# A change to a kernel

A Trainium2 kernel in raw Bass. Each change is traced through the code before it is run; then its result is given, and at the end why.

## The inputs

From the reference program:

~~~python
kernel_name = 'mk_decoder_preln_d1_seqx_r4_d495e4'
~~~

The reference program's inputs, by name, type and shape:

~~~text
x: float32 [2, 1024, 256]
ctx_1024: float32 [2, 154, 256]
fside_Bx16xSxS2_0: float32 [2, 16, 1024, 154]
mask_Bx16xSxS2_bk1: bool [2, 16, 1024, 154]
L0_attn_w_qkv: float32 [256, 768]
L0_attn_w_out: float32 [512, 256]
L0_attn_alpha: float32 [16]
L0_attn_beta: float32 [16]
L0_xattn_Wq: float32 [256, 1024]
L0_xattn_bq: float32 [1024]
L0_xattn_Wk: float32 [256, 1024]
L0_xattn_bk: float32 [1024]
L0_xattn_Wv: float32 [256, 1024]
L0_xattn_bv: float32 [1024]
L0_xattn_Wo: float32 [1024, 256]
L0_xattn_bo: float32 [256]
L0_ffn_gate_w: float32 [8, 256]
L0_ffn_gate_b: float32 [8]
L0_ffn_w1: float32 [8, 256, 352]
L0_ffn_b1: float32 [8, 352]
L0_ffn_w3: float32 [8, 256, 352]
L0_ffn_b3: float32 [8, 352]
L0_ffn_w2: float32 [8, 352, 256]
L0_ffn_b2: float32 [8, 256]
L0_ffn_sw1: float32 [256, 352]
L0_ffn_sb1: float32 [352]
L0_ffn_sw3: float32 [256, 352]
L0_ffn_sb3: float32 [352]
L0_ffn_sw2: float32 [352, 256]
L0_ffn_sb2: float32 [256]
~~~

## The kernel

This version passes the check below. Parts that the changes do not touch are left out, as marked.

~~~python
from collections import namedtuple
from contextlib import ExitStack
import numpy as np
import concourse.bass as bass
from concourse import mybir
ALU = mybir.AluOpType
ACT = mybir.ActivationFunctionType
AX = mybir.AxisListType
F32 = mybir.dt.float32
U8 = mybir.dt.uint8
I32 = mybir.dt.int32
U32 = mybir.dt.uint32
P = 128
B = 2
S = 1024
D = 256
N = B * S
NT = N // P
NCH = 4
# ... lines 20 to 24 left out
NE = 8
F = 352
MT = [(0, 128), (128, 128), (256, 96)]
# ... lines 28 to 36 stand in the diff
NA = 10
ADDS = []
for _s in range(NS):
    if _s not in MIXED:
        ADDS.append((_s, 0))
    elif MIXED.index(_s) % 2:
# ... lines 43 to 50 stand in the diff
    def __init__(self, sem, events):
        self.sem = sem
        self.at = {event: n + 1 for n, event in enumerate(events)}
        self.count = 0
    def __getitem__(self, event):
        return self.at[event]
    def next(self, event):
        self.count += 1
        assert self.at[event] == self.count, (event, self.count)
        return self.sem, 1
class Steps:
    def __init__(self, sem):
        self.sem = sem
        self.count = 0
    def next(self):
        self.count += 1
        return self.sem, 1
# ... lines 68 to 71 left out
    def wait_ge(self, sem, n):
        if n > self.past.get(id(sem), 0):
            self.engine.wait_ge(sem, n)
            self.past[id(sem)] = n
Use = namedtuple("Use", "i e empty filled drained")
class Banks:
# ... lines 78 to 83 left out
    def fill(self, key, i, back):
        e, empty = self.given[i]
# ... lines 86 to 89 left out
    def take(self, key, drains=1):
        i = self.turn % 8
        self.turn += 1
        self.drains[i] += drains
        return self.fill(key, i, i)
# ... lines 95 to 108 left out
TRIOS = [(0, 3), (3, 6), (6, 8)]
ORDER = [2 * j + r for lo, hi in TRIOS for r in range(2) for j in range(lo, hi)]
CROSSED = [ORDER[i ^ (i // 4 % 2)] for i in range(H)]
PHI = [("k", 0), ("k", 1), ("q", 0), ("q", 1)]
PHK = [("k", 0), ("k", 1)]
# ... lines 114 to 122 stand in the diff
    return v.rearrange("(a n) -> a n", a=1).broadcast_to([P, n])
def per_token(v):
    return v.rearrange("p (t a) -> p t a", a=1).broadcast_to([P, 4, NE])
def per_expert(v):
    return v.rearrange("p (a n) -> p a n", a=1).broadcast_to([P, 4, NE])
def by_slot(v, n):
    return v.rearrange("p (s a) -> p s a", a=1).broadcast_to([P, n, NE])
def by_end(v, n):
    return v.rearrange("p (a n) -> p a n", a=1).broadcast_to([P, n, NE])
def decoder(nc, A, xs, out):
    with ExitStack() as ctx:
        def sb(name, shape, dt=F32):
            return ctx.enter_context(nc.sbuf_tensor(name, shape, dt))
        def sem(name):
            return ctx.enter_context(nc.semaphore(name))
        def signal(name, events):
            return Signal(sem(name), events)
        pb = ctx.enter_context(nc.psum_tensor("pb", [P, 8, 512], F32))
        full = [sem(f"full{i}") for i in range(8)]
        free = [sem(f"free{i}") for i in range(8)]
        bank = Banks()
        x = sb("x", [P, NT, D])
        ident = sb("ident", [P, P])
# ... lines 146 to 163 left out
        mx = sb("mx", [P, 4, 4, H])
        gw = sb("gw", [P, 2, 32])
# ... lines 166 to 172 stand in the diff
        tokid = sb("tokid", [P, NT, 4], I32)
        b13 = sb("b13", [P, 2, 3])
        sw1 = sb("sw1", [P, 2, F])
        sw3 = sb("sw3", [P, 2, F])
        sw2 = sb("sw2", [P, 3, D])
        hA0 = sb("hA0", [P, 256])
        hZ = sb("hZ", [P, 3, 256])
        lg = sb("lg", [P, 4, NE])
        ga = sb("ga", [P, 4, NE])
# ... lines 182 to 189 left out
        nti = sb("nti", [P, NE], I32)
        ntf = sb("ntf", [P, NE])
# ... lines 192 to 204 stand in the diff
        vr = [KV[:, a:a + 256].rearrange("p (g n) -> p g n", g=4) for a in (3488, 4768)]
        eb = KV[:, 0:NE * 704]
        ebM = KV[:, NE * 704:(NE + 2) * 704].rearrange("p (g n) -> p g n", g=2)
# ... lines 208 to 215 left out
        ew2 = R3[:, 0:NE * 768]
        wout = sb("wout", [P, 4, D])
# ... lines 218 to 220 left out
        R2 = sb("R2", [P, 7168])
# ... lines 222 to 226 left out
        xsl = R2[:, 0:NR * D].rearrange("p (s r n) -> p s r n", s=NR, r=4)
        xsw = R2[:, 2048:2048 + 4 * NS].rearrange("p (s n) -> p s n", s=NS)
        xsT = R2[:, 2192:2704].rearrange("p (s k r b) -> p s k r b", s=2, r=4, k=2)
        sA = R2[:, 2704:3408].rearrange("p (s n) -> p s n", s=2)
# ... lines 231 to 240 stand in the diff
        kvb = R1[:, 2048:3072].rearrange("p (k n) -> p k n", k=2)
        runs = [R1[:, a:a + 4096].rearrange("p (w j n) -> p w j n", w=2, j=4) for a in (3072, 8192)]
        tmps = [R1[:, 7168:8192], R2[:, 1024:2048]]
# ... lines 244 to 246 left out
        att = [R1[:, a:a + 2464].rearrange("p (h k) -> p h k", h=H) for a in (4576, 2048, 7040)]
        wts = [KV[:, 5024:7584], R1[:, 9504:12064]]
# ... lines 249 to 263 stand in the diff
        in_cst = sem("in_cst")
        in_bv = sem("in_bv")
        in_x = [sem(f"in_x{c}") for c in range(NCH)]
# ... lines 267 to 273 left out
        in_sm = sem("in_sm")
        in_fs = [sem(f"in_fs{s}") for s in range(2)]
        in_mk = [sem(f"in_mk{s}") for s in range(2)]
        in_ew = sem("in_ew")
        in_ew2 = sem("in_ew2")
# ... lines 279 to 284 stand in the diff
        base_out3 = sem("base_out3")
# ... lines 286 to 312 left out
        xsb = signal("xsb", range(NCH))
        gatexp = signal("gatexp", range(NCH))
        gated = signal("gated", range(NCH))
# ... lines 316 to 323 stand in the diff
        copied = signal("copied", range(NX))
# ... lines 325 to 330 stand in the diff
        def spent(kc):
# ... lines 332 to 335 left out
        def _(e):
            w = Waits(e)
            def turned(k, c):
                for h in range(2):
# ... lines 340 to 344 left out
                    w.wait_ge(free[u.e], u.empty)
# ... lines 346 to 408 left out
            def divided(c):
                quarters = [bank.take(("div", c, t)) for t in range(4)]
# ... lines 411 to 492 left out
            def product(u8, hf):
# ... lines 494 to 499 left out
                for n in range(8):
                    u, to = uses[n // 2], 64 * (n % 2 ^ n // 4)
                    w.wait_ge(free[u.e], u.empty)
                    e.matmul(pb[to:to + 64, u.i, 0:256], vm[b][:, 8 * hf + n, :], turned_in(n), start=True, stop=False)
                for g in range(2):
                    for r in (0, 2, 1, 3):
                        u, to = uses[2 * g + r // 2], 64 * (r % 2 ^ g)
# ... lines 507 to 645 left out
            place(3)
# ... lines 647 to 656 stand in the diff
                for q in range(2):
                    u = bank.take(("hid", s, q))
                    w.wait_ge(free[u.e], u.empty)
                    for k in range(2):
                        ins = e.matmul(pb[:, u.i, 0:F], xsT[:, s % 2, k, :, :].rearrange("p r b -> p (r b)"),
                                       ew13[:, bass.ds(w_reg[s] * 1408 + q * 704 + k * F, F)],
# ... lines 663 to 678 stand in the diff
                w.wait_ge(hsilu.sem, hsilu[s])
                w.wait_ge(free[u.e], u.empty)
                for m, (lo, mw) in enumerate(MT):
                    ins = e.transpose(pb[0:mw, u.i, m * P:(m + 1) * P], sZ[:, s % 2, lo:lo + mw], ident[:, :])
                ins.then_inc(full[u.i], 1)
            def results(s):
# ... lines 685 to 687 left out
                w.wait_ge(in_ew2, 272)
                w.wait_ge(unit.sem, unit[0])
                w.wait_ge(free[u.e], u.empty)
                for m, mw in enumerate(HT):
                    ins = e.matmul(pb[:, u.i, 0:D], sT[0:mw, s % 2, m, :],
# ... lines 693 to 708 stand in the diff
                if s == 0:
# ... lines 710 to 722 left out
                if s - 2 in MIXED:
# ... lines 724 to 729 stand in the diff
            def turned(k, c):
# ... lines 731 to 735 left out
                for h in range(2):
                    u = bank["xnT", k, c, h]
                    w.wait_ge(full[u.i], u.filled)
                    e.copy(xnT[:, r, h, :], pb[:, u.i, :]).then_inc(free[u.i], 1)
            def normalise(k, c):
                n = NORMS.index((k, c))
                if n >= 2:
                    d = bank[("xnT", *NORMS[n - 2], 1)]
                    w.wait_ge(full[d.i], d.filled)
                    w.wait_ge(to_xs, 128 * sum(kc[0] == 3 for kc in NORMS[:n - 1]))
# ... lines 746 to 916 left out
            def silu(s):
                w.wait_ge(hmul.sem, hmul[s])
                e.activation(sZ[:, s % 2, :], sZ[:, s % 2, :], ACT.Silu).then_inc(*hsilu.next(s))
            def hidden_turned(s):
# ... lines 921 to 923 left out
                    w.wait_ge(full[d.i], d.filled)
# ... lines 925 to 975 stand in the diff
                    shared_silu(3, 1)
                if s < NS:
# ... lines 978 to 980 left out
                if s == 0:
# ... lines 982 to 996 stand in the diff
            w = Waits(e)
            def stats(k, c, lo=0, hi=4):
# ... lines 999 to 1015 left out
            def normalise(k, c):
                n = NORMS.index((k, c))
                if n >= 2:
                    d = bank[("xnT", *NORMS[n - 2], 1)]
                    w.wait_ge(full[d.i], d.filled)
                    w.wait_ge(to_xs, 128 * sum(kc[0] == 3 for kc in NORMS[:n - 1]))
# ... lines 1022 to 1040 left out
                e.tensor_scalar(dec2[:, :, :], dec2[:, :, :], 1.0, None, ALU.add).then_inc(*decay.next("add"))
                w.wait_ge(decay.sem, decay["add"])
# ... lines 1043 to 1124 left out
            def scores(t, groups=range(3)):
# ... lines 1126 to 1133 left out
                for g in groups:
                    lo, hi = TRIOS[g]
# ... lines 1136 to 1187 left out
            def step(op, *args, **kw):
                w.wait_ge(chain.sem, chain.count)
                op(*args, **kw).then_inc(*chain.next())
# ... lines 1191 to 1194 left out
            def gate(c, amid=None):
# ... lines 1196 to 1227 left out
                w.wait_ge(chain.sem, chain.count)
                e.tensor_tensor(gt[:, :, :], o1[:, 4 * c:4 * c + 4, :], o2[:, 4 * c:4 * c + 4, :], ALU.add
                                ).then_inc(*gated.next(c))
            def place(c):
# ... lines 1232 to 1237 left out
                         ALU.add)
                p4 = pb[:, u.i, 0:32].rearrange("p (t n) -> p t n", t=4)
# ... lines 1240 to 1246 stand in the diff
                w.wait_ge(chain.sem, chain.count)
                e.tensor_copy(pos[:, c, :, :], posf[:, :, :]).then_inc(*placed.next(c))
# ... lines 1249 to 1321 left out
            for u8 in range(1, NU):
# ... lines 1323 to 1369 left out
                if u8 in (2, 4, 6):
# ... lines 1371 to 1380 stand in the diff
            stats(3, 3, 0, 2)
# ... lines 1382 to 1384 left out
            n_e = cnt[:, 4, :]
# ... lines 1386 to 1407 left out
            w.wait_ge(chain.sem, chain.count)
            e.tensor_copy(sei[:, :, 0:NA], seA).then_inc(*slots.next("early"))
            shared_out(2, 1)
            logits(3)
            gate(3, lambda: shared_act(3, 0))
# ... lines 1413 to 1429 stand in the diff
                step(e.tensor_tensor_scan, end[:, :], ones[:, 0:NE], ntf[:, :], 0.0, ALU.mult, ALU.add)
                step(e.tensor_scalar, end[:, :], end[:, :], float(NF - NA), None, ALU.min)
# ... lines 1432 to 1437 left out
            def late_slots():
# ... lines 1439 to 1445 left out
                step(e.tensor_tensor, ntf2[:, 0:m], se[:, 0, 1:m + 1], se[:, 0, 0:m], ALU.is_gt)
                step(e.scalar_tensor_tensor, out=need[:, NA + 1:NF], in0=ntf2[:, 0:m], scalar=16.0,
# ... lines 1448 to 1474 stand in the diff
                f = FULL.index(s)
                w.wait_ge(slots.sem, slots["early" if f < NA else "late"])
                b_reg[s] = e.value_load(sei[0:1, 0, f:f + 1], min_val=0, max_val=NE - 1)
            def hidden(s):
# ... lines 1479 to 1491 left out
                w.wait_ge(free[v.i], v.drained)
# ... lines 1493 to 1499 stand in the diff
                    u = bank["hid", s, q]
# ... lines 1501 to 1506 left out
                e.tensor_tensor(sZ[:, i2, :], sZ[:, i2, :], sA[:, i2, :], ALU.mult).then_inc(*hmul.next(s))
            def results(s):
                u = bank["y", s]
# ... lines 1510 to 1522 stand in the diff
            for s in range(NS + 2):
                if s + 1 < NS:
# ... lines 1525 to 1536 left out
                    late_jumps()
# ... lines 1538 to 1546 stand in the diff
        def _(e):
# ... lines 1548 to 1556 left out
            def rooting(k, c):
# ... lines 1558 to 1564 left out
                e.tensor_tensor(sd_, var, cst[:, 0:1].broadcast_to([P, 4]), ALU.add).then_inc(*rooted.next(((k, c), 0)))
                e.tensor_tensor(nm_, mean, cst[:, 2:3].broadcast_to([P, 4]), ALU.mult).then_inc(*rooted.next(((k, c), 1)))
                w.wait_ge(rooted.sem, rooted[(k, c), 0])
                e.tensor_tensor(rs_, sd_, cst[:, 1:2].broadcast_to([P, 4]), ALU.pow).then_inc(*rooted.next(((k, c), 2)))
                w.wait_ge(rooted.sem, rooted[(k, c), 2])
                e.tensor_tensor(nm_, nm_, rs_, ALU.mult).then_inc(*rooted.next(((k, c), 3)))
            def scale(t):
                a4 = t % 4
                w.wait_ge(summed.sem, summed[t])
                w.wait_ge(zeroed.sem, zeroed[f"pad{t % 2}"])
# ... lines 1575 to 1586 left out
            def scatter_rows(c, k, i):
                e.indirect_dma_start(
                    out=xs, out_offset=bass.IndirectOffsetOnAxis(ap=pos[:, c, k, i:i + 1].bitcast(U32), axis=0),
                    in_=xn[:, NORMS.index((3, c)) % 2, i, :], in_offset=None).then_inc(to_xs, 16)
            def second_weights(c):
                w.wait_ge(to_xs, 128 * c + 64)
                w.wait_ge(in_sm, 224)
                b2 = NORMS.index((3, c)) % 2
                e.tensor_copy(xn[:, b2, :, D + 1:D + 3].bitcast(I32), tokid[:, 4 * c:4 * c + 4, 2:4])
                e.tensor_copy(xn[:, b2, :, D + 3], wsel[:, 1, :]).then_inc(*second.next(c))
# ... lines 1597 to 1602 stand in the diff
                if between is not None:
# ... lines 1604 to 1607 left out
            def add_sb2(c):
                w.wait_ge(in_sm, 224)
# ... lines 1610 to 1659 left out
            w.wait_ge(to_xs, 128 * 2)
# ... lines 1661 to 1669 left out
            w.wait_ge(to_xs, 128 * 3)
# ... lines 1671 to 1673 left out
            w.wait_ge(base_out, 80)
# ... lines 1675 to 1680 stand in the diff
                if follows:
                    f = FULL.index(s)
                    w.wait_ge(slots.sem, slots["early" if f < NA else "late"])
# ... lines 1684 to 1692 left out
                if k or FULL.index(s) >= NA:
                    w.wait_ge(base_out3, 16)
# ... lines 1695 to 1704 stand in the diff
            xv = A["x"].rearrange("b (t p) d -> p (b t) d", p=P)
# ... lines 1706 to 1728 left out
            e.dma_start(wout[:, :, :], A["L0_attn_w_out"].rearrange("(k p) n -> p k n", p=P)).then_inc(in_wout, 16)
# ... lines 1730 to 1733 left out
            e.dma_start(boB[:, :], rows(A["L0_xattn_bo"], D)).then_inc(in_wo, 16)
            e.dma_start(bvT[:, :], A["bvT"]).then_inc(in_bv, 16)
            e.dma_start(gw[:, :, :], A["gateT"]).then_inc(in_sm, 16)
# ... lines 1737 to 1743 stand in the diff
            e.dma_start(sw1[:, :, :], A["L0_ffn_sw1"].rearrange("(k p) n -> p k n", p=P)).then_inc(in_sm, 16)
            e.dma_start(sw3[:, :, :], A["L0_ffn_sw3"].rearrange("(k p) n -> p k n", p=P)).then_inc(in_sm, 16)
            e.dma_start(sw2[:, 0:2, :], A["L0_ffn_sw2"][0:256].rearrange("(k p) n -> p k n", p=P)).then_inc(in_sm, 16)
# ... lines 1747 to 1753 stand in the diff
            def fetch_w13(lo, hi):
                for ex in range(lo, hi):
                    for q, wm in enumerate(("L0_ffn_w1", "L0_ffn_w3")):
                        e.dma_start(ew13[:, ex * 1408 + q * 704:ex * 1408 + q * 704 + 704].rearrange(
                            "p (k n) -> p k n", k=2), A[wm][ex].rearrange("(k p) n -> p k n", p=P)).then_inc(in_ew, 16)
            def fetch_w2():
                for ex in range(NE):
                    e.dma_start(ew2[:, ex * 768:ex * 768 + 512].rearrange("p (k n) -> p k n", k=2),
                                A["L0_ffn_w2"][ex, 0:256].rearrange("(k p) n -> p k n", p=P)).then_inc(in_ew2, 16)
                    e.dma_start(ew2[0:96, ex * 768 + 512:ex * 768 + 768], A["L0_ffn_w2"][ex, 256:352]
                                ).then_inc(in_ew2, 16)
                e.dma_start(ew2[96:97, :].rearrange("a (e n) -> a e n", e=NE)[:, :, 512:768],
                            A["L0_ffn_b2"].rearrange("(a e) n -> a e n", a=1)).then_inc(in_ew2, 16)
            def fetch_eb(lo, hi):
                e.dma_start(eb[:, lo * 704:hi * 704], A["ebias"][:, lo * 704:hi * 704].broadcast_to(
                    [P, (hi - lo) * 704])).then_inc(in_ew, 16)
            def base(c, to):
                d = bank["so", c, 1, 1]
                w.wait_ge(free[d.i], d.drained)
                e.dma_start(out[c * CT:c * CT + CT, :].rearrange("(t p) d -> p t d", p=P),
                            x[:, 4 * c:4 * c + 4, :]).then_inc(to, 16)
# ... lines 1775 to 1802 stand in the diff
                        e.dma_start(out[lo:hi, :], A["x"].rearrange("b s d -> (b s) d")[0:hi - lo, :]
                                    ).then_inc(base_out, 16)
# ... lines 1805 to 1826 left out
            w.wait_ge(to_xs, 128 * 3)
            w.wait_ge(slots.sem, slots["early"])
# ... lines 1829 to 1832 left out
            for s in range(NR, NA):
                read(s)
                if s == NR:
# ... lines 1836 to 1845 stand in the diff
                w.wait_ge(to_out[a % 2], added(a))
def layout(inputs):
# ... lines 1848 to 1876 left out
    o["selT"] = np.tile(sel.transpose(2, 1, 0), (4, 1, 1))
# ... lines 1878 to 1884 stand in the diff
    o["tokid"] = np.ascontiguousarray(np.stack([tok, tok, tok + N, tok], axis=2))
    pad = np.zeros((ZROWS - 2 * N, XW), np.float32)
# ... lines 1887 to 1895 left out
def kernel(**inputs):
# ... lines 1897 to 1904 left out
    xs = nc.dram_tensor("xs_dram", (XROWS, XW), F32, kind="Internal").ap()
# ... lines 1906 to 1908 left out
~~~

## The check

Each version is built for the chip and then run in the instruction-level simulator with its race detector on. The run must end, and the outputs must be finite and agree with the reference within bounds. A version can fail by a data race, a semaphore race, a deadlock, NaN or inf, wrong values, a read of memory that it has not written, or a refusal by the build. The simulator fills memory that was never written with NaN and refuses most reads of bytes that still belong to an earlier tile.

## Change 1, to the kernel above

~~~diff
--- before.py
+++ after.py
@@ -28,9 +28,11 @@
 HT = [128, 128, 97]
 BIG = 3.0e38
 RG = 17 * P
-NF = 2 * N // P
-MIXED = (14, 16, 22, 24)
+NF = 28
+MIXED = (11, 14, 17, 20, 23, 26)
 NX = len(MIXED)
+NQ = 4 * NX
+NY = 8
 NS = NF + NX
 FULL = [s for s in range(NS) if s not in MIXED]
 XW = D + 4
@@ -43,8 +45,11 @@
         _pair = MIXED[MIXED.index(_s) - 1], _s
         ADDS += [(m, k) for k in (1, 2) for m in _pair]
 ADD = {sk: a for a, sk in enumerate(ADDS)}
-XROWS = NE * RG + 2 * NX * P
-ZROWS = 2 * N + NE * P + 2 * NX * P
+IDLE = 2 * P
+XROWS = NE * RG + IDLE + NQ * 32
+BLANK = 2048
+ZROWS = 2 * N + BLANK
+FETCH = {(5, 0): 0, (7, 0): 1, (10, 0): 2, (13, 0): 3, (11, 2): 4, (19, 0): 5}
 NU = NT // 2
 NR = 8
 class Signal:
@@ -114,9 +119,9 @@
 SPLIT = [(1, 0), (3, 3)]
 SHARED = [(c, half) for c in range(NCH) for half in range(2)]
 def rows_read(s):
-    return 16 * sum(8 if r in MIXED else 4 for r in range(s % NR, s + 1, NR))
+    return 64 * sum(r not in MIXED for r in range(s % NR, s + 1, NR))
 def meta_read(s):
-    return 16 * sum(2 if r in MIXED else 1 for r in range(s % NR, s + 1, NR))
+    return 16 * sum(r not in MIXED for r in range(s % NR, s + 1, NR))
 def heads_of(t):
     return [(0, 8), (8, H)] if t in (0, 14) else [(0, H)]
 def rows(v, n):
@@ -166,7 +171,10 @@
         gl = sb("gl", [P, P])
         gbB = sb("gbB", [P, NE])
         iot = sb("iot", [P, NE])
-        eoff = sb("eoff", [P, NE])
+        places = sb("places", [P, NE + 5])
+        eoff = places[:, 0:NE]
+        quarter = places[:, NE:NE + 4]
+        inner = places[:, NE + 4:NE + 5]
         slot = sb("slot", [P, NF])
         pace = sb("pace", [P, NF])
         need = sb("need", [P, NF], I32)
@@ -192,13 +200,13 @@
         end = sb("end", [P, NE])
         early = sb("early", [P, NE])
         ntf2 = sb("ntf2", [P, NF - NA])
-        n64 = sb("n64", [P, NE])
+        n32 = sb("n32", [P, NE])
         late = sb("late", [P, NE])
         whole = sb("whole", [P, NE])
         jump = sb("jump", [P, NE])
         sei = sb("sei", [P, 2, NF], I32)
-        hei = sb("hei", [P, 2, 2 * NX], I32)
-        prow = sb("prow", [P, NE], I32)
+        hei = sb("hei", [P, NQ], I32)
+        fetched = sb("fetched", [P, 2, NX], I32)
         KV = sb("KV", [P, NE * 960])
         kT = KV[:, 0:2464].rearrange("p (b j n) -> p b j n", b=B, j=8)
         vm = [KV[:, a:a + 1024].rearrange("p (h n) -> p h n", h=H) for a in (2464, 3744)]
@@ -231,10 +239,12 @@
         sZ = R2[:, 3408:4112].rearrange("p (s n) -> p s n", s=2)
         sT = R2[:, 4112:4880].rearrange("p (s m q) -> p s m q", s=2, m=3)
         cmp_ = R2[:, 4880:4880 + (NF - NA) * NE].rearrange("p (s n) -> p s n", s=NF - NA)
-        cmpH = R2[:, 5056:5056 + 2 * NX * NE].rearrange("p (s n) -> p s n", s=2 * NX)
-        se = R2[:, 5120:5120 + 2 * (NF - NA)].rearrange("p (i s) -> p i s", i=2)
-        seH = R2[:, 5168:5168 + 4 * NX].rearrange("p (i s) -> p i s", i=2)
-        sM = R2[:, 5248:5248 + D * NX].rearrange("p (i n) -> p i n", i=NX)
+        se = R2[:, 5024:5024 + 2 * (NF - NA)].rearrange("p (i s) -> p i s", i=2)
+        seH = R2[:, 5064:5064 + 2 * NQ].rearrange("p (i s) -> p i s", i=2)
+        cmpH = R2[:, 5120:5120 + NQ * NE].rearrange("p (s n) -> p s n", s=NQ)
+        seQ = R2[:, 5312:5312 + 2 * NX].rearrange("p (i s) -> p i s", i=2)
+        xgk = R2[:, 6912:7168]
+        sM = R2[:, 5376:5376 + D * NX].rearrange("p (i n) -> p i n", i=NX)
         R1 = sb("R1", [P, 12288])
         qb = R1[:, 0:1024].rearrange("p (k n) -> p k n", k=2)
         kb = R1[:, 1024:2048].rearrange("p (k n) -> p k n", k=2)
@@ -249,15 +259,20 @@
         cmpA = R1[:, 12064:12064 + NA * NE].rearrange("p (s n) -> p s n", s=NA)
         seA = R1[:, 12192:12192 + 2 * NA].rearrange("p (i s) -> p i s", i=2)
         ew13 = R1[:, 0:NE * 1408]
-        sY = R1[:, 11264:12288].rearrange("p (s n) -> p s n", s=4)
         xf = x[:, :, :].rearrange("p t d -> p (t d)")
         xnf = xn[:, :, :, :].rearrange("p b i n -> p (b i n)")
         xnTf = xnT[:, :, :, :].rearrange("p r k n -> p (r k n)")
         wqf = wq[:, :, :].rearrange("p k n -> p (k n)")
         wof = wo[:, :, :].rearrange("p j n -> p (j n)")
+        wutf = wout[:, :, :].rearrange("p j n -> p (j n)")
+        sY = [R1[:, a:a + D] for a in range(11264, 12288, D)] + [v[:, a:a + D] for v, a in (
+            (wof, 1536), (wof, 1792), (xf, 3584), (xf, 3840))]
         mw13 = [[v[:, a:a + 1408].rearrange("p (q k n) -> p q k n", q=2, k=2) for v, a in sides]
-                for sides in (((xf, 0), (xf, 1408)), ((wqf, 0), (wof, 0)))]
-        mw2 = [[v[:, a:a + 768].rearrange("p (m n) -> p m n", m=3) for a in (0, 768)] for v in (xnf, xnTf)]
+                for sides in (((wqf, 0), (xnf, 0), (xnTf, 0)), ((xf, 0), (xf, 1408), (xnTf, 1408)))]
+        mw2 = [[v[:, 0:768].rearrange("p (m n) -> p m n", m=3) for v in sides]
+               for sides in ((wof, wof[:, 768:1536], sw2[:, :, :].rearrange("p m n -> p (m n)")),
+                             (xf[:, 2816:3584], wutf, hZ[:, :, :].rearrange("p m n -> p (m n)")))]
+        xg = xnf[:, 1408:1408 + 2 * XW].rearrange("p (g n) -> p g n", g=2)
         in_id = sem("in_id")
         in_ctx = sem("in_ctx")
         in_bqk = sem("in_bqk")
@@ -279,6 +294,8 @@
         in_row = [sem(f"in_row{i}") for i in range(NR)]
         in_meta = [sem(f"in_meta{i}") for i in range(NR)]
         in_bias = [sem(f"in_bias{g}") for g in range(2)]
+        in_mrow = [sem(f"in_mrow{g}") for g in range(2)]
+        in_mw2 = [sem(f"in_mw2{g}") for g in range(2)]
         to_xs = sem("to_xs")
         pad_xs = sem("pad_xs")
         base_out = sem("base_out")
@@ -316,8 +333,7 @@
         placed = signal("placed", range(NCH))
         second = signal("second", range(NCH))
         chain = Steps(sem("chain"))
-        prows = signal("prows", [0])
-        slots = signal("slots", ["early", "late", "halves"])
+        slots = signal("slots", ["early", "late", "quarters", "fetched"])
         hBs = signal("hBs", [(half, m) for half in range(2) for m in range(3)])
         hAs = signal("hAs", [(c, h, m) for c, h in SHARED if c != 2 for m in range(3)])
         hZs = signal("hZs", [(c, h, m) for c, h in SHARED for m in range(3)])
@@ -325,6 +341,7 @@
         hmul = signal("hmul", range(NS))
         hsilu = signal("hsilu", range(NS))
         rowsT = signal("rowsT", range(NS))
+        noted = signal("noted", MIXED)
         unit = signal("unit", [0])
         def added(a):
             return 16 * (a // 2 + 1)
@@ -647,10 +664,20 @@
             w_reg = {}
             def expert(s):
                 if s in MIXED:
+                    n = 4 * MIXED.index(s)
+                    w.wait_ge(slots.sem, slots["quarters"])
+                    w_reg[s] = e.value_load(hei[0:1, n:n + 1], min_val=0, max_val=NE - 1)
                     return
                 f = FULL.index(s)
                 w.wait_ge(slots.sem, slots["early" if f < NA else "late"])
                 w_reg[s] = e.value_load(sei[0:1, 0, f:f + 1], min_val=0, max_val=NE - 1)
+            def rows_mixed(s):
+                u = bank.take(("xg", s))
+                w.wait_ge(noted.sem, noted[s])
+                w.wait_ge(free[u.e], u.empty)
+                for k in range(2):
+                    ins = e.transpose(pb[:, u.i, k * P:(k + 1) * P], xgk[:, k * P:(k + 1) * P], ident[:, :])
+                ins.then_inc(full[u.i], 1)
             def hidden(s):
                 w.wait_ge(rowsT.sem, rowsT[s])
                 w.wait_ge(in_ew, 304)
@@ -663,16 +690,19 @@
                                        start=(k == 0), stop=(k == 1))
                     ins.then_inc(full[u.i], 1)
             def hidden_mixed(s):
-                g = MIXED.index(s) % 2
+                i = MIXED.index(s)
                 w.wait_ge(rowsT.sem, rowsT[s])
-                w.wait_ge(copied.sem, copied[MIXED.index(s)])
+                w.wait_ge(in_ew, 304)
+                w.wait_ge(copied.sem, copied[i])
                 for q in range(2):
                     u = bank.take(("hid", s, q))
                     w.wait_ge(free[u.e], u.empty)
                     for k in range(2):
-                        for h in range(2):
-                            ins = e.matmul(pb[64 * h:64 * h + 64, u.i, 0:F], xsT[:, s % 2, k, 2 * h:2 * h + 2, :].rearrange("p r b -> p (r b)"),
-                                           mw13[g][h][:, q, k, :], start=(k == 0), stop=(k == 1))
+                        e.matmul(pb[0:32, u.i, 0:F], xsT[:, s % 2, k, 0, :],
+                                 ew13[:, bass.ds(w_reg[s] * 1408 + q * 704 + k * F, F)], start=(k == 0), stop=(k == 1))
+                        for h in range(1, 4):
+                            ins = e.matmul(pb[32 * h:32 * h + 32, u.i, 0:F], xsT[:, s % 2, k, h, :],
+                                           mw13[i % 2][h - 1][:, q, k, :], start=(k == 0), stop=(k == 1))
                     ins.then_inc(full[u.i], 1)
             def hidden_turned(s):
                 u = bank.take(("hT", s))
@@ -693,16 +723,20 @@
                                    ew2[0:mw, bass.ds(w_reg[s] * 768 + m * D, D)], start=(m == 0), stop=(m == 2))
                 ins.then_inc(full[u.i], 1)
             def results_mixed(s):
-                g = MIXED.index(s) % 2
+                i = MIXED.index(s)
                 u = bank.take(("y", s))
                 d = bank["hT", s]
                 w.wait_ge(free[d.i], d.drained)
+                w.wait_ge(in_ew2, 272)
+                w.wait_ge(in_mw2[i % 2], 96 * (i // 2 + 1))
                 w.wait_ge(unit.sem, unit[0])
                 w.wait_ge(free[u.e], u.empty)
                 for m, mw in enumerate(HT):
-                    for h in range(2):
-                        ins = e.matmul(pb[64 * h:64 * h + 64, u.i, 0:D], sT[0:mw, s % 2, m, 64 * h:64 * h + 64],
-                                       mw2[g][h][0:mw, m, :], start=(m == 0), stop=(m == 2))
+                    e.matmul(pb[0:32, u.i, 0:D], sT[0:mw, s % 2, m, 0:32],
+                             ew2[0:mw, bass.ds(w_reg[s] * 768 + m * D, D)], start=(m == 0), stop=(m == 2))
+                    for h in range(1, 4):
+                        ins = e.matmul(pb[32 * h:32 * h + 32, u.i, 0:D], sT[0:mw, s % 2, m, 32 * h:32 * h + 32],
+                                       mw2[i % 2][h - 1][0:mw, m, :], start=(m == 0), stop=(m == 2))
                 ins.then_inc(full[u.i], 1)
             shared_out(3, 0)
             for s in range(NS + 2):
@@ -724,6 +758,8 @@
                     results_mixed(s - 2)
                 elif s >= 2 and s != NS:
                     results(s - 2)
+                if s + 2 in MIXED:
+                    rows_mixed(s + 2)
         @block.scalar
         def _(e):
             w = Waits(e)
@@ -925,51 +961,32 @@
                 w.wait_ge(full[u.i], u.filled)
                 e.copy(sT[:, s % 2, 0:2, :], pb[:, u.i, 0:256].rearrange("p (m q) -> p m q", m=2))
                 e.copy(sT[0:96, s % 2, 2, :], pb[0:96, u.i, 256:384]).then_inc(free[u.i], 1)
-            def copy_weights(i, part):
-                g, h, q = i % 2, part // 2, part % 2
-                if part == 0:
-                    w.wait_ge(slots.sem, slots["halves"])
-                    w.wait_ge(in_ew2, 272)
+            def copy_weights(i, h):
+                if h == 1:
+                    w.wait_ge(slots.sem, slots["quarters"])
+                    w.wait_ge(in_ew, 304)
                     w.wait_ge(base_out, 80)
                     w.wait_ge(base_out3, 16)
                     w.wait_ge(to_xs, 128 * NCH)
                     d = bank["so", 3, 1, 1]
                     w.wait_ge(full[d.i], d.filled)
                     if i >= 2:
-                        d = bank["y", MIXED[i - 2]]
+                        d = bank["hid", MIXED[i - 2], 1]
                         w.wait_ge(full[d.i], d.filled)
-                n = 2 * i + h
-                v = e.value_load(hei[0:1, 0, n:n + 1], min_val=0, max_val=NE - 1)
-                if q == 0:
-                    e.dma_start(ebM[64 * h:64 * h + 64, g, :], A["ebias"][:, bass.ds(v * 704, 704)].broadcast_to([64, 704])
-                                ).then_inc(in_bias[g], 16)
-                e.copy(mw13[g][h][:, q, :, :].rearrange("p k n -> p (k n)"), ew13[:, bass.ds(v * 1408 + q * 704, 704)])
-                if q == 0:
-                    e.copy(mw2[g][h][:, 0:2, :].rearrange("p m n -> p (m n)"), ew2[:, bass.ds(v * 768, 512)])
-                else:
-                    ins = e.copy(mw2[g][h][0:97, 2, :], ew2[0:97, bass.ds(v * 768 + 512, 256)])
-                    if h == 1:
-                        ins.then_inc(*copied.next(i))
-            def close_rows(lo, hi):
-                w.wait_ge(prows.sem, prows[0])
-                for ex in range(lo, hi):
-                    v = e.value_load(prow[0:1, ex:ex + 1], min_val=ex * RG, max_val=ex * RG + N)
-                    e.dma_start(xs[bass.ds(v, P), :], A["pad"][ex * P:(ex + 1) * P, :]).then_inc(pad_xs, 16)
+                n = 4 * i + h
+                v = e.value_load(hei[0:1, n:n + 1], min_val=0, max_val=NE - 1)
+                for q in range(2):
+                    ins = e.copy(mw13[i % 2][h - 1][:, q, :, :].rearrange("p k n -> p (k n)"),
+                                 ew13[:, bass.ds(v * 1408 + q * 704, 704)])
+                if h == 3:
+                    ins.then_inc(*copied.next(i))
             def read_meta(s):
                 if s >= NR:
                     w.wait_ge(in_meta[s % NR], meta_read(s - NR))
-                if s in MIXED:
-                    w.wait_ge(slots.sem, slots["halves"])
-                    for h in range(2):
-                        n = 2 * MIXED.index(s) + h
-                        v = e.value_load(hei[0:1, 1, n:n + 1], min_val=0, max_val=XROWS - 64)
-                        e.dma_start(xsw[64 * h:64 * h + 64, s, :], xs[bass.ds(v, 64), D:XW]
-                                    ).then_inc(in_meta[s % NR], 16)
-                else:
-                    f = FULL.index(s)
-                    w.wait_ge(slots.sem, slots["early" if f < NA else "late"])
-                    v = e.value_load(sei[0:1, 1, f:f + 1], min_val=0, max_val=XROWS - P)
-                    e.dma_start(xsw[:, s, :], xs[bass.ds(v, P), D:XW]).then_inc(in_meta[s % NR], 16)
+                f = FULL.index(s)
+                w.wait_ge(slots.sem, slots["early" if f < NA else "late"])
+                v = e.value_load(sei[0:1, 1, f:f + 1], min_val=0, max_val=XROWS - P)
+                e.dma_start(xsw[:, s, :], xs[bass.ds(v, P), D:XW]).then_inc(in_meta[s % NR], 16)
             shared_first(3, 1)
             for s in range(NS + 1):
                 if s == 0:
@@ -982,15 +999,10 @@
                     w.wait_ge(to_xs, 128 * 3)
                     read_meta(0)
                     read_meta(1)
-                if s + 2 == FULL[NA]:
-                    w.wait_ge(to_xs, 128 * NCH)
-                    w.wait_ge(pad_xs, 16 + 16 * NE)
-                if s + 2 < NS:
+                if s + 2 < NA:
                     read_meta(s + 2)
-                if 1 <= s <= 4:
-                    close_rows(2 * s - 2, 2 * s)
                 for i, m in enumerate(MIXED):
-                    if m - 5 <= s < m - 1:
+                    if m - 4 <= s < m - 1:
                         copy_weights(i, s - (m - 5))
         @block.vector
         def _(e):
@@ -1240,7 +1252,7 @@
                 w.wait_ge(chain.sem, chain.count)
                 e.tensor_tensor(ga[:, :, :], p4, cnt[:, 0:4, :], ALU.add).then_inc(free[u.i], 1)
                 w.wait_ge(free[u.i], u.drained)
-                step(e.tensor_tensor, ga[:, :, :], ga[:, :, :], per_expert(eoff[:, :]), ALU.add)
+                step(e.tensor_tensor, ga[:, :, :], ga[:, :, :], per_expert(eoff), ALU.add)
                 for i, ox in enumerate((o1, o2)):
                     step(e.tensor_tensor, gt[:, :, :], ga[:, :, :], ox[:, 4 * c:4 * c + 4, :], ALU.mult)
                     step(e.tensor_reduce, posf[:, i, :], gt[:, :, :], AX.X, ALU.add)
@@ -1371,10 +1383,25 @@
                     stats(3, u8 // 2 - 1, 0, 2)
                 if u8 < 7:
                     attended(u8 - 1)
+            def note(s):
+                i = MIXED.index(s)
+                if i:
+                    d = bank["xg", MIXED[i - 1]]
+                    w.wait_ge(full[d.i], d.filled)
+                w.wait_ge(in_mrow[i % 2], 16 * (i // 2 + 1))
+                e.tensor_copy(xsw[:, s, :].bitcast(I32), xg[:, i % 2, D:XW].bitcast(I32))
+                e.tensor_copy(xgk.rearrange("p (k q f) -> p q k f", k=2, q=4),
+                              xg[:, i % 2, 0:D].rearrange("p (q k f) -> p q k f", q=4, k=2)).then_inc(*noted.next(s))
             def rows_turned(s):
                 if s >= 2:
                     d = bank["hid", s - 2, 1]
                     w.wait_ge(full[d.i], d.filled)
+                if s in MIXED:
+                    u = bank["xg", s]
+                    w.wait_ge(full[u.i], u.filled)
+                    e.tensor_copy(xsT[:, s % 2, :, :, :].rearrange("p k r b -> p (k r b)"), pb[:, u.i, 0:D]
+                                  ).then_inc(*rowsT.next(s))
+                    return
                 w.wait_ge(in_row[s % NR], rows_read(s))
                 e.transpose(xsT[:, s % 2, :, :, :], xsl[:, s % NR, :, :].rearrange("p r (k f) -> p k r f", k=2)
                             ).then_inc(*rowsT.next(s))
@@ -1413,17 +1440,13 @@
             shared_act(3, 1)
             rows_turned(0)
             place(3)
-            step(e.tensor_tensor, ntf[:, :], n_e, eoff[:, :], ALU.add)
-            w.wait_ge(chain.sem, chain.count)
-            e.tensor_copy(prow[:, :], ntf[:, :]).then_inc(*prows.next(0))
             shared_out(3, 0)
             def late_ends():
-                w.wait_ge(prows.sem, prows[0])
-                step(e.tensor_scalar, ntf[:, :], n_e, 63.0, None, ALU.add)
+                step(e.tensor_scalar, ntf[:, :], n_e, 31.0, None, ALU.add)
                 step(e.tensor_copy, nti[:, :], ntf[:, :])
-                step(e.tensor_single_scalar, nti[:, :], nti[:, :], 6, ALU.logical_shift_right)
-                step(e.tensor_copy, n64[:, :], nti[:, :])
-                step(e.tensor_single_scalar, nti[:, :], nti[:, :], 1, ALU.logical_shift_right)
+                step(e.tensor_single_scalar, nti[:, :], nti[:, :], 5, ALU.logical_shift_right)
+                step(e.tensor_copy, n32[:, :], nti[:, :])
+                step(e.tensor_single_scalar, nti[:, :], nti[:, :], 2, ALU.logical_shift_right)
                 step(e.tensor_copy, ntf[:, :], nti[:, :])
                 step(e.tensor_tensor, ntf[:, :], ntf[:, :], early[:, :], ALU.subtract)
             def late_jumps():
@@ -1448,27 +1471,34 @@
                      in1=pace[:, NA:NF - 1], op0=ALU.mult, op1=ALU.add)
                 w.wait_ge(chain.sem, chain.count)
                 e.tensor_copy(sei[:, :, NA:NF], se).then_inc(*slots.next("late"))
-            def halves_ends():
+            def quarters_ends():
                 w.wait_ge(slots.sem, slots["late"])
-                step(e.scalar_tensor_tensor, out=ntf[:, :], in0=whole[:, :], scalar=-2.0, in1=n64[:, :],
-                     op0=ALU.mult, op1=ALU.add)
+                step(e.tensor_scalar, whole[:, :], whole[:, :], 4.0, None, ALU.mult)
+                step(e.tensor_tensor, ntf[:, :], n32[:, :], whole[:, :], ALU.subtract)
                 step(e.tensor_tensor_scan, end[:, :], ones[:, 0:NE], ntf[:, :], 0.0, ALU.mult, ALU.add)
-                step(e.tensor_scalar, jump[:, :], whole[:, :], -2.0, float(2 * RG // P), ALU.mult, ALU.add)
-                step(e.tensor_tensor, jump[:, :], jump[:, :], ntf[:, :], ALU.subtract)
-                step(e.scalar_tensor_tensor, out=jump[:, 0:NE - 1], in0=whole[:, 1:NE], scalar=2.0,
-                     in1=jump[:, 0:NE - 1], op0=ALU.mult, op1=ALU.add)
-                step(e.tensor_scalar, jump[:, NE - 1:NE], jump[:, NE - 1:NE], float(2 * NX), None, ALU.add)
-                step(e.tensor_tensor, cmpH, by_slot(slot[:, 0:2 * NX], 2 * NX), by_end(end[:, :], 2 * NX), ALU.is_ge)
-            def halves_slots():
+                step(e.tensor_tensor, jump[:, :], whole[:, :], ntf[:, :], ALU.add)
+                step(e.tensor_scalar, jump[:, :], jump[:, :], -1.0, float(RG // 32), ALU.mult, ALU.add)
+                step(e.tensor_tensor, jump[:, 0:NE - 1], jump[:, 0:NE - 1], whole[:, 1:NE], ALU.add)
+                step(e.tensor_scalar, jump[:, NE - 1:NE], jump[:, NE - 1:NE], float(IDLE // 32), None, ALU.add)
+                step(e.tensor_tensor, cmpH, by_slot(slot[:, 0:NQ], NQ), by_end(end[:, :], NQ), ALU.is_ge)
+            def quarters_slots():
                 step(e.tensor_reduce, seH[:, 0, :], cmpH, AX.X, ALU.add)
-                step(e.tensor_tensor, cmpH, cmpH, by_end(jump[:, :], 2 * NX), ALU.mult)
+                step(e.tensor_tensor, cmpH, cmpH, by_end(jump[:, :], NQ), ALU.mult)
                 step(e.tensor_reduce, seH[:, 1, :], cmpH, AX.X, ALU.add)
-                step(e.tensor_tensor, seH[:, 1, :], seH[:, 1, :], slot[:, 0:2 * NX], ALU.add)
-                step(e.tensor_scalar, seH[:, 1, :], seH[:, 1, :], whole[:, 0:1], whole[:, 0:1], ALU.add, ALU.add)
-                step(e.tensor_scalar, seH[:, 1, :], seH[:, 1, :], 64.0, None, ALU.mult)
+                step(e.tensor_tensor, seH[:, 1, :], seH[:, 1, :], slot[:, 0:NQ], ALU.add)
+                step(e.tensor_scalar, seH[:, 1, :], seH[:, 1, :], whole[:, 0:1], 32.0, ALU.add, ALU.mult)
                 step(e.tensor_scalar, seH[:, 0, :], seH[:, 0, :], float(NE - 1), None, ALU.min)
                 w.wait_ge(chain.sem, chain.count)
-                e.tensor_copy(hei[:, :, :], seH).then_inc(*slots.next("halves"))
+                e.tensor_copy(hei[:, :], seH[:, 0, :]).then_inc(*slots.next("quarters"))
+            def quarters_rows():
+                w.wait_ge(slots.sem, slots["quarters"])
+                q4 = seH[:, :, :].rearrange("p i (s h) -> p (i s) h", h=4)
+                step(e.tensor_tensor, q4, q4, quarter.rearrange("p (a h) -> p a h", a=1).broadcast_to([P, 2 * NX, 4]),
+                     ALU.mult)
+                step(e.tensor_reduce, seQ[:, :, :].rearrange("p i s -> p (i s)"), q4, AX.X, ALU.add)
+                step(e.tensor_scalar, seQ[:, 1, :], seQ[:, 1, :], inner, None, ALU.add)
+                w.wait_ge(chain.sem, chain.count)
+                e.tensor_copy(fetched[:, :, :], seQ).then_inc(*slots.next("fetched"))
             w.wait_ge(in_ew, 304)
             b_reg = {}
             def bias_of(s):
@@ -1493,7 +1523,7 @@
                 e.tensor_tensor(sZ[:, i2, :], sZ[:, i2, :], sA[:, i2, :], ALU.mult).then_inc(*hmul.next(s))
             def hidden_mixed(s):
                 i2, g = s % 2, MIXED.index(s) % 2
-                w.wait_ge(in_bias[g], 32 * (MIXED.index(s) // 2 + 1))
+                w.wait_ge(in_bias[g], 16 * (MIXED.index(s) // 2 + 1))
                 d = bank["hT", s - 2]
                 w.wait_ge(full[d.i], d.filled)
                 for q, sX in enumerate((sA, sZ)):
@@ -1510,13 +1540,17 @@
                 w.wait_ge(full[u.i], u.filled)
                 if s in MIXED:
                     y = sM[:, MIXED.index(s), :]
+                    w.wait_ge(noted.sem, noted[s])
                 else:
                     f = FULL.index(s)
-                    y = sY[:, f % 4, :]
-                    if f >= 4:
-                        a = ADD[FULL[f - 4], 0]
+                    y = sY[f % NY]
+                    if f >= NY:
+                        a = ADD[FULL[f - NY], 0]
                         w.wait_ge(to_out[a % 2], added(a))
-                w.wait_ge(in_meta[s % NR], meta_read(s))
+                    if f == NY - 2:
+                        w.wait_ge(base_out, 80)
+                        w.wait_ge(base_out3, 16)
+                    w.wait_ge(in_meta[s % NR], meta_read(s))
                 e.tensor_scalar(y, pb[:, u.i, 0:D], xsw[:, s, 3:4], None, ALU.mult).then_inc(free[u.i], 1)
             e.memset(sT[96:97, :, 2, :], 1.0).then_inc(*unit.next(0))
             bias_of(0)
@@ -1538,9 +1572,13 @@
                 if s == 4:
                     late_slots()
                 if s == 5:
-                    halves_ends()
+                    quarters_ends()
                 if s == 6:
-                    halves_slots()
+                    quarters_slots()
+                if s == 7:
+                    quarters_rows()
+                if s + 3 in MIXED:
+                    note(s + 3)
                 if s + 1 < NS and s + 1 not in MIXED:
                     bias_of(s + 1)
         @block.gpsimd
@@ -1597,6 +1635,7 @@
                 w.wait_ge(second.sem, second[c])
             def scatter(c, between=None):
                 w.wait_ge(placed.sem, placed[c])
+                w.wait_ge(pad_xs, 16 * (XROWS // BLANK))
                 w.wait_ge(to_xs, 128 * c)
                 for i in range(4):
                     scatter_rows(c, 0, i)
@@ -1675,6 +1714,19 @@
             def add(a, rows, to):
                 e.indirect_dma_start(out=out, out_offset=bass.IndirectOffsetOnAxis(ap=to.bitcast(U32), axis=0),
                                      in_=rows, in_offset=None, compute_op=ALU.add).then_inc(to_out[a % 2], 16)
+            def fetch_mixed(i):
+                w.wait_ge(slots.sem, slots["fetched"])
+                w.wait_ge(to_xs, 128 * NCH)
+                if i >= 2:
+                    w.wait_ge(noted.sem, noted[MIXED[i - 2]])
+                    w.wait_ge(hmul.sem, hmul[MIXED[i - 2]])
+                e.indirect_dma_start(out=xg[:, i % 2, :], out_offset=None, in_=xs,
+                                     in_offset=bass.IndirectOffsetOnAxis(ap=fetched[:, 1, i:i + 1].bitcast(U32), axis=0)
+                                     ).then_inc(in_mrow[i % 2], 16)
+                e.indirect_dma_start(out=ebM[:, i % 2, :], out_offset=None,
+                                     in_=A["ebias"].rearrange("a (e n) -> (a e) n", e=NE),
+                                     in_offset=bass.IndirectOffsetOnAxis(ap=fetched[:, 0, i:i + 1].bitcast(U32), axis=0)
+                                     ).then_inc(in_bias[i % 2], 16)
             for a, (s, k) in enumerate(ADDS):
                 before = ADDS[a - 1] if a else None
                 follows = a > 2 and k == 0 and before[1] == 0 and s != FULL[NA]
@@ -1695,10 +1747,12 @@
                 if k:
                     add(a, sM[:, MIXED.index(s), :], xsw[:, s, k:k + 1])
                 else:
-                    add(a, sY[:, FULL.index(s) % 4, :], xsw[:, s, 0:1])
+                    add(a, sY[FULL.index(s) % NY], xsw[:, s, 0:1])
                 if a == 0:
                     for i in range(4):
                         scatter_rows(3, 1, i)
+                if (s, k) in FETCH:
+                    fetch_mixed(FETCH[s, k])
         @block.sync
         def _(e):
             w = Waits(e)
@@ -1737,7 +1791,7 @@
             e.dma_start(gbB[:, :], rows(A["L0_ffn_gate_b"], NE)).then_inc(in_sm, 16)
             e.dma_start(b13[:, :, :], A["b13"]).then_inc(in_sm, 16)
             e.dma_start(iot[:, :], A["iota"]).then_inc(in_sm, 16)
-            e.dma_start(eoff[:, :], A["eoff"]).then_inc(in_sm, 16)
+            e.dma_start(places[:, :], A["places"]).then_inc(in_sm, 16)
             e.dma_start(slot[:, :], A["slot"]).then_inc(in_sm, 16)
             e.dma_start(pace[:, :], A["pace"]).then_inc(in_sm, 16)
             e.dma_start(tokid[:, :, :], A["tokid"]).then_inc(in_sm, 16)
@@ -1747,7 +1801,10 @@
             e.dma_start(sw2[0:96, 2, :], A["L0_ffn_sw2"][256:352]).then_inc(in_sm, 16)
             e.dma_start(sb2B, rows(A["L0_ffn_sb2"], D)).then_inc(in_sm, 16)
             e.dma_start(tri, A["tri"]).then_inc(in_sm, 16)
-            e.dma_start(xs[NE * RG:XROWS, :], A["pad"][NE * P:, :]).then_inc(pad_xs, 16)
+            def blank(lo, hi):
+                for n in range(lo, hi):
+                    e.dma_start(xs[n * BLANK:n * BLANK + BLANK, :], A["pad"]).then_inc(pad_xs, 16)
+            blank(0, 5)
             for key in (("con", B - 1, 2), ("pj", 3, "q", 1)):
                 d = bank[key]
                 w.wait_ge(full[d.i], d.filled)
@@ -1775,28 +1832,39 @@
             def read(s):
                 if s >= NR:
                     w.wait_ge(rowsT.sem, rowsT[s - NR])
-                if s in MIXED:
-                    w.wait_ge(slots.sem, slots["halves"])
-                    for h in range(2):
-                        n = 2 * MIXED.index(s) + h
-                        v = e.value_load(hei[0:1, 1, n:n + 1], min_val=0, max_val=XROWS - 64)
-                        for q in range(4):
-                            e.dma_start(xsl[32 * q:32 * q + 32, s % NR, 2 * h:2 * h + 2, :],
-                                        xs[bass.ds(v, 64), 64 * q:64 * q + 64].rearrange("(r b) n -> b r n", r=2)
-                                        ).then_inc(in_row[s % NR], 16)
-                else:
-                    f = FULL.index(s)
-                    v = e.value_load(sei[0:1, 1, f:f + 1], min_val=0, max_val=XROWS - P)
-                    for q in range(4):
-                        e.dma_start(xsl[32 * q:32 * q + 32, s % NR, :, :],
-                                    xs[bass.ds(v, P), 64 * q:64 * q + 64].rearrange("(r b) n -> b r n", r=4)
-                                    ).then_inc(in_row[s % NR], 16)
+                f = FULL.index(s)
+                v = e.value_load(sei[0:1, 1, f:f + 1], min_val=0, max_val=XROWS - P)
+                for q in range(4):
+                    e.dma_start(xsl[32 * q:32 * q + 32, s % NR, :, :],
+                                xs[bass.ds(v, P), 64 * q:64 * q + 64].rearrange("(r b) n -> b r n", r=4)
+                                ).then_inc(in_row[s % NR], 16)
+                if s >= NA:
+                    w.wait_ge(in_meta[s % NR], meta_read(s - NR))
+                    e.dma_start(xsw[:, s, :], xs[bass.ds(v, P), D:XW]).then_inc(in_meta[s % NR], 16)
+            def fetch_w2_mixed(i):
+                w.wait_ge(slots.sem, slots["quarters"])
+                w.wait_ge(in_ew2, 272)
+                d = bank["so", 3, 1, 1]
+                w.wait_ge(full[d.i], d.filled)
+                w.wait_ge(base_out, 80)
+                w.wait_ge(base_out3, 16)
+                if i >= 2:
+                    d = bank["y", MIXED[i - 2]]
+                    w.wait_ge(full[d.i], d.filled)
+                for h in range(1, 4):
+                    v = e.value_load(hei[0:1, 4 * i + h:4 * i + h + 1], min_val=0, max_val=NE - 1)
+                    to = mw2[i % 2][h - 1]
+                    e.dma_start(to[:, 0:2, :].rearrange("p m n -> p (m n)"), ew2[:, bass.ds(v * 768, 512)]
+                                ).then_inc(in_mw2[i % 2], 16)
+                    e.dma_start(to[0:97, 2, :], ew2[0:97, bass.ds(v * 768 + 512, 256)]).then_inc(in_mw2[i % 2], 16)
             for t in range(2):
                 fetch_side(t)
             for t in range(NT):
                 if t >= 2:
                     fetch_side(t)
                 fetch_mask(t)
+                if t in (2, 3):
+                    blank(2 * t + 1, 2 * t + 3)
                 if t == 4:
                     for lo in (N, 2 * N):
                         hi = min(lo + N, ZROWS)
@@ -1836,10 +1904,11 @@
                     base(3, base_out3)
             w.wait_ge(slots.sem, slots["late"])
             w.wait_ge(to_xs, 128 * NCH)
-            w.wait_ge(pad_xs, 16 + 16 * NE)
-            w.wait_ge(slots.sem, slots["halves"])
             for s in range(NA, NS):
-                read(s)
+                if s not in MIXED:
+                    read(s)
+                if s - 5 in MIXED:
+                    fetch_w2_mixed(MIXED.index(s - 5))
             w.wait_ge(base_out, 80)
             w.wait_ge(base_out3, 16)
             for a in (len(ADDS) - 2, len(ADDS) - 1):
@@ -1878,7 +1947,9 @@
     o["ident"] = np.eye(P, dtype=np.float32)
     o["cst"] = np.tile(np.array([1e-5, -0.5, -1.0, 0.0], np.float32), (P, 1))
     o["tri"] = np.triu(np.ones((P, P), np.float32), 1)
-    o["eoff"] = np.tile(np.arange(NE).astype(np.float32) * RG, (P, 1))
+    p = np.arange(P)
+    o["places"] = np.concatenate([np.tile(np.arange(NE) * RG, (P, 1)), p[:, None] // 32 == np.arange(4),
+                                  p[:, None] % 32], axis=1).astype(np.float32)
     o["pace"] = np.tile(np.array([16 * ((ADD[s, 0] - 1) // 2) for s in FULL[1:]] + [0], np.float32), (P, 1))
     o["slot"] = np.tile(np.arange(NF).astype(np.float32), (P, 1))
     tok = np.arange(N, dtype=np.int32).reshape(NT, P).T
~~~

### Trace

1. The diff, in order.
 - Constants: NF 32→28, six mixed slots, NQ=24, NY=8, NS=34, XROWS, BLANK, ZROWS, FETCH.
 - `rows_read`/`meta_read` count only unmixed slots.
 - SBUF: `places`, `n32`, `hei`, `fetched`; R2 views (`se`, `seH`, `cmpH`, `seQ`, `xgk`, `sM`); `sY`, `mw13`, `mw2`, `xg` over finished buffers.
 - Semaphores: `in_mrow`, `in_mw2`, `noted`, events of `slots`; `prows` goes.
 - PE: `rows_mixed` takes a PSUM bank `("xg", s)`; mixed matmuls in four 32-row parts.
 - Scalar: `copy_weights` for parts 1 to 3; `close_rows` goes; metadata only for s<10.
 - Vector: `note`, a mixed branch in `rows_turned`, quarter arithmetic, changed waits in `results`.
 - GpSimd: `fetch_mixed`, a `pad_xs` wait before scatters.
 - Sync: `blank`, `read` with metadata, `fetch_w2_mixed`.
 - Layout: `places`.

2. Do the constants agree? NS=28+6=34. XROWS=8·2176+256+768=18432, which is 9·2048. `blank(0, 5)`, then `blank(5, 7)` at t=2 and `blank(7, 9)` at t=3 give nine DMAs and `pad_xs`=144; `16 * (XROWS // BLANK)` is 144. ZROWS=6144, so the two zeroing ranges are 2048–4096 and 4096–6144, and with three `base` DMAs `base_out` is 80. These close.

3. Is there room for all tokens? Remainders are at most three quarters for each expert, 24 in all. If more than 28 whole tiles exist, at most 135−112=23 quarters remain. At least 26 whole tiles exist, so at most two full slots idle, the 256 rows of IDLE. The capacity holds.

4. Are quarter rows right? `jump` is 68 − W[j] − n[j] + W[j+1], with W=4·whole, and the last gains 8. Slot q past j experts gets q + Σjump + W[0], times 32. That is the expert base plus its whole tiles plus the slot's place. Idle slots start at row 17664 and end at 18432. `quarter` picks the slot's quarter per partition and `inner` adds 0 to 31. Closed by `float(IDLE // 32)`.

5. Do the R2 views overlap? `cmp_` ends at 5024, `se` at 5060, `seH` at 5112, `cmpH` at 5312, `seQ` at 5324, `sM` runs 5376–6912, `xgk` 6912–7168. They are disjoint and fit 7168. `xg` ends at xnf 1928, after the 1408 of `mw13`. The shapes of `xnT`, `wq` and `wo` are in lines left out.

6. Is the mixed row layout right? The old DVE path places feature 64q+32k+f on partition 32q+f of chunk k. `"p (k q f) -> p q k f"` puts that feature at column 128k+32q+f of `xgk`, and the PE transpose moves it to partition 32q+f. The copy writes `(k r b)` in token order. The values agree.

7. Can fetches lock against notes? `fetch_mixed(0)` follows the add for slot 5, whose results come in vector trip 7; it also needs `fetched`, made in trip 7. `note(11)` stands in trip 8. Fetch 2 follows add 10 (trip 12) and needs `hmul[11]`; `note(17)` is in trip 14. Fetch 4 follows `(11, 2)`, for which results(14) come in trip 16; `note(23)` is in trip 20. Fetch 5 follows add 19 (trip 21); `note(26)` is in trip 23. No cycle here.

8. Second-layer weights: each i makes six DMAs, 96 on `in_mw2[i % 2]`, matching `96 * (i // 2 + 1)`. Fetch i+2 first waits for `bank["y", MIXED[i]]` to fill, which comes after the PE has waited for fetch i. Sync trip 16 brings weights for slot 11 after `rowsT[8]`; PE needs them in trip 13, so that order can be met. Metadata by scalar (s<10) and sync (s≥10) share `in_meta`, and the sync one waits `meta_read(s - NR)` first; full counts as the Trainium skill's DMA page asks.

9. Matmul parts start at PSUM partitions 0, 32, 64, 96. The skill's PSUM page says groups in different quadrants of one bank are independent, so four groups with `start` in one bank keep their sums.

10. The new PSUM bank user. PE: `u = bank.take(("xg", s))`, then `w.wait_ge(free[u.e], u.empty)`, two transposes, `ins.then_inc(full[u.i], 1)`. In `take`, the default `drains=1` runs `self.drains[i] += drains`, so the plan expects one increment of `free[u.i]` for this use. Who makes it?

11. The readers of `("xg", s)` are `note`, which only waits on `full` of the previous one, and `rows_turned`. The latter ends `pb[:, u.i, 0:D]` with `.then_inc(*rowsT.next(s))` and then `return`. `rowsT.next` returns the `rowsT` semaphore with 1. There is no `.then_inc(free[u.i], 1)`. The key is new, so no unchanged, left-out line can name it. Compare `results`: its read of the bank ends `.then_inc(free[u.i], 1)`. So the free semaphore falls one short of the planned drains of that bank.

12. Does a later use wait on the lost count? `rows_mixed(11)` is at the end of PE trip 9. The next takes are hid10 twice, hT9, y8 (trip 10), then hid11 twice, hT10, y9 (trip 11). With `i = self.turn % 8`, y9 is the eighth and lands on the xg bank. `results(9)` waits `free[u.e]` for `u.empty`. The body of `fill` is partly left out, but `take` passes `self.fill(key, i, i)`, so the bank names itself as the one to be drained, and `drained` counts all drains given to it. Every other drain adds its own planned one, so no surplus covers the gap.

13. Could the wait be skipped by `Waits`? `if n > self.past.get(id(sem), 0)` skips only values already waited for. The value needed includes the xg drain and is one above what this bank's semaphore can reach, so it is issued. PE stops in trip 11 before y9. Vector's `results(9)` in the same trip then waits for `full` of that bank, scalar and GpSimd follow, and the run cannot end. No data race or NaN is needed on the way.

14. Remaining places: f=6 of `sY` reuses x after `base_out` 80 and `base_out3` 16; `xg` reuse waits `noted`, `ebM` reuse waits `hmul`; `xgk` reuse waits the previous xg `full`. These close. Dynamic SBUF columns in `ew2[:, bass.ds(v * 768, 512)]` as a DMA source are new to this queue; the Trainium skill names entry 0 of the DGE table as the SBUF base, which leaves no printed obstacle.

15. Weighing: the missing free increment of the xg bank bites on every schedule, at `results(9)` in PE trip 11. No other place printed yields a failure. The forecast is a deadlock: PE waits for ever on the `free` semaphore of the bank that `rows_mixed(11)` took.

Verdict before the run: it deadlocks (chance of passing: 4 in 100).

### Result

The version deadlocked.

~~~text
DeadlockException: Deadlock detected!
simulate(): machine quiescent with 6 timeline(s) still parked — deadlock:
  Core 0: DVE waits for PE, PE waits for ACT, ACT waits for DVE.
  Core 0: DVE is stuck at I-8132 (EventSemaphore, just before kernel.py:1554): full5 (Sem105) is 63 and must be >= 64. PE I-2977 (Matmult, kernel.py:722) would add 1, but comes 5 instructions after I-11270, where PE is stuck; 12 more instructions would add to it.
  Core 0: PE is stuck at I-11270 (FusedRegOps, just before kernel.py:722): free5 (Sem113) is 44 and must be >= 45. ACT I-5940 (TensorCopy, kernel.py:963) would add 1, but comes 14 instructions after I-5907, where ACT is stuck; 12 more instructions would add to it.
  Core 0: ACT is stuck at I-5907 (Activation, kernel.py:955): hmul (Sem206) is 12 and must be >= 13. DVE I-8167 (TensorTensor, kernel.py:1523) would add 1, but comes 14 instructions after I-8132, where DVE is stuck; 21 more instructions would add to it.
  Core 0: PL is stuck at I-9315 (EventSemaphore, just before kernel.py:1715): free5 (Sem113) is 44 and must be >= 46. ACT I-5940 (TensorCopy, kernel.py:963) would add 1, but comes 14 instructions after I-5907, where ACT is stuck; 12 more instructions would add to it.
  Core 0: SP is stuck at I-10487 (TensorLoad, kernel.py:1836): rowsT (Sem208) is 13 and must be >= 14. DVE I-8147 (StreamTranspose, kernel.py:1406) would add 1, but comes 7 instructions after I-8132, where DVE is stuck; 20 more instructions would add to it.
~~~

## Trying a fix

Steps 10 to 13 found this. PE sticks with free5 at 44, needing 45, because `rows_turned` spends its copy's increment on `rowsT`. The plan must expect none: `hidden_mixed` already waits for `rowsT[s]` before the bank's next use, so `drains=0` fits without another instruction.

~~~diff
--- before.py
+++ after.py
@@ -673,5 +673,5 @@
                 w_reg[s] = e.value_load(sei[0:1, 0, f:f + 1], min_val=0, max_val=NE - 1)
             def rows_mixed(s):
-                u = bank.take(("xg", s))
+                u = bank.take(("xg", s), drains=0)
                 w.wait_ge(noted.sem, noted[s])
                 w.wait_ge(free[u.e], u.empty)
~~~

With `drains=0` the planned count equals the increments made. Four takes follow in the next trip; then PE's `hidden_mixed` waits for `rowsT[s]` before y lands on the xg bank, so the DVE read is ordered before that write. The risks are left-out lines of `fill`, which likely only carry the unchanged count forward, and a later fault in mixed slots that the deadlock hid. The printed waits and counts there close, so passing is likelier. Chance of passing: 77 in 100.

The patched version passed the check.

The run bears out the cause and the unchanged count; the patched version was not run on a chip. This cures the fault: `rowsT[s]` already orders the bank's next writer after the DVE read, so no order is added and no part of the change is lost. "The plan must expect none" is too strong: one planned drain with a real increment of `free` would also balance. The forecast guessed at the left-out body of `fill`, and said so.

## Why change 1 failed

The rule that decides the case comes from the code: each drain that `take` plans through `self.drains[i] += drains` needs an increment of that bank's `free` semaphore. Before the change, slot rows went from `xsl` to `xsT` by the DVE transpose without a PSUM bank, so `rowsT` alone was enough and no drain was planned for them. A chip was not run, but by the code PE waits there for a value that only increments standing behind this wait could supply, so it would hang too.

The trace in hindsight. The forecast was right, and steps 10 to 13 decided it. The message confirms the place, and the passing run fits step 12's reading of the partly left-out body of `fill`.

Recounted and holding: nine blank DMAs give 144, idle rows run from 17664 to 18432, the R2 views end at 7168, and each weight fetch adds 96. Step 2 misnames the "two zeroing ranges": the printed DMA fills `out[lo:hi, :]` from `A["x"]`, not with zeros. Its ranges and its count of 80 stand.

Step 5 left the shapes of `xnT`, `wq` and `wo` open, and step 2 took `base_out` 80 partly from left-out lines; the patched version keeps both.

To carry over. When a change adds a user of a rotating bank whose planned drain count has a default, find, for each planned drain, an increment of that bank's `free` semaphore that comes after the read. If there is none because the reader signals another semaphore, check that the count is set to 0 and that this other semaphore orders the bank's next writer.
